# Transformer layer: self-attention, cross-attention, then routed top-2 expert feed-forward

A Trainium2 kernel in raw Bass, and a series of changes to it. Each change is traced through the code, then its result is given.

The kernel runs three stages in turn, self-attention, cross-attention and experts, on a residual `X` that stays in SBUF, with PSUM tensors allocated per stage. In cross-attention every engine walks the same step list through `walk`, and a `Count` object turns the steps already taken into semaphore values. For each of 13 key tiles the tensor engine writes scores into a two-buffer `ps_s`, adds the negated row maximum through `row_one` and `q_neg`, and the scalar engine exponentiates into `pexp`; projections, maxima and output products share the three banks of `ps_ring`, guarded by `filled` and `drained`. Operands are split into high and low float32r parts, and the projections and score products take three of the four cross terms. The expert stage transposes `X` tiles through `ps_x`, gates them, builds token lists with the GPSIMD and vector engines, and runs the experts on weights staged through the two `w_raw` buffers.

## The inputs

The reference program's inputs, by name, type and shape:

~~~text
x: float32 [4, 512, 256]
ctx_1024: float32 [4, 1601, 256]
L0_attn_in_proj_w: float32 [768, 256]
L0_attn_in_proj_b: float32 [768]
L0_attn_out_proj_w: float32 [256, 512]
L0_attn_out_proj_b: float32 [256]
L0_attn_dyn_w: float32 [240, 256]
L0_attn_dyn_b: float32 [240]
L0_xattn_w_q: float32 [256, 1024]
L0_xattn_w_kv: float32 [256, 2048]
L0_xattn_w_out: float32 [1024, 256]
L0_xattn_b_out: float32 [256]
L0_ffn_Wg: float32 [256, 8]
L0_ffn_W1: float32 [8, 256, 512]
L0_ffn_b1: float32 [8, 512]
L0_ffn_W2: float32 [8, 512, 256]
L0_ffn_b2: float32 [8, 256]
~~~

## The kernel

This version passes the check below. Parts that the changes do not touch are left out, as marked.

~~~python
from contextlib import ExitStack
import concourse.bass as bass
from concourse import mybir
P = 128
F32 = mybir.dt.float32
F32R = mybir.dt.float32r
U32 = mybir.dt.uint32
ALU = mybir.AluOpType
ACT = mybir.ActivationFunctionType
AX = mybir.AxisListType
B, N, E = 4, 512, 256
EC = E // P
NC = N // P
M = 1601
SH_, SD = 16, 16
TAPS, PAD_L = 15, 7
XH, XD = 16, 64
PAIRS = XH // 2
QUADS = XH // 4
MT = (M + P - 1) // P
M_LAST = M - (MT - 1) * P
CW = 402
KC0 = [0, CW, 2 * CW, M - CW]
NE, HID, TOPK = 8, 512, 2
HC = HID // P
QKV = 3 * E
DYN = SH_ * TAPS
ALLW = QKV + DYN
HALF = ALLW // 2
EPS = 1e-5
def sems(ctx, nc, names):
    return {n: ctx.enter_context(nc.semaphore(n)) for n in names.split()}
def need(eng, sem, value):
    if not isinstance(value, int) or value > 0:
        eng.wait_ge(sem, value)
def self_attention(nc, a, X, consts, loads, x1_hi, x1_lo):
    ident, ones, neghalf = consts["ident"], consts["ones"], consts["neghalf"]
    with ExitStack() as ctx:
        def sb(name, shape, dt=F32):
            return ctx.enter_context(nc.sbuf_tensor("sa_" + name, shape, dt))
# ... lines 41 to 77 left out
        ps_qkv = ctx.enter_context(nc.psum_tensor("ps_qkv", [P, 2, 2, 512], F32))
        ps_cat = ctx.enter_context(nc.psum_tensor("ps_cat", [P, 2, 512], F32))
        ps_out = ctx.enter_context(nc.psum_tensor("ps_out", [P, 512], F32))
        ps_x1 = ctx.enter_context(nc.psum_tensor("ps_x1", [P, 512], F32))
# ... lines 82 to 88 left out
        RSTD_AT = 2
# ... lines 90 to 202 left out
            def project(c, t):
                if t == 0:
                    pe.wait_ge(s["x_lo_done" if c > 0 else "x_hi_done"], c + 1)
                n = B * c + t
                for h in range(2):
                    if n < 2:
                        pe.wait_ge(s["fold_evac"], 2)
                        pe.wait_ge(s["w_hi_done"], h + 1)
                    else:
                        pe.wait_ge(s["qkv_ready"], 2 * (n - 2) + h + 1)
                    for q, (xx, ww) in enumerate(((xT_hi, w_hi), (xT_lo, w_hi), (xT_hi, w_lo))):
                        if n < 2 and q == 1:
                            pe.wait_ge(s["x_lo_done"], c + 1)
                        if n < 2 and q == 2:
                            pe.wait_ge(s["w_lo_done"], h + 1)
                        for k in range(EC):
                            nc.tensor.matmul(ps_qkv[:, n % 2, h, 0:HALF], xx[:, c % 2, k, t],
                                                   ww[:, k, h * HALF:(h + 1) * HALF],
                                                   start=q == 0 and k == 0, stop=False)
                    if n < 2:
                        pe.wait_ge(s["bias_ready"], 1)
                    nc.tensor.matmul(ps_qkv[:, n % 2, h, 0:HALF], sel[:], bias2[:, h * HALF:(h + 1) * HALF],
                                     start=False, stop=True).then_inc(s["qkv_mm"], 1)
# ... lines 226 to 315 left out
        def _(dve):
            done = [0]
            def link(ins):
                done[0] += 1
                ins.then_inc(s["step"], 1)
                dve.wait_ge(s["step"], done[0])
# ... lines 322 to 414 left out
            def normalise(c):
                dve.wait_ge(s["rstd_done"], c + 1)
                for t in range(B):
                    nc.vector.tensor_scalar(X[:, t * NC + c], y[:, t], mv[:, t, 0:1], rstd[:, t:t + 1],
                                            ALU.subtract, ALU.mult).then_inc(s["x1_done"], 1)
            def low_x1(c, t):
                n = B * c + t
# ... lines 422 to 424 left out
                nc.vector.tensor_tensor(x1s_lo[:, n % 2], ps_x1[:, 0:E].rearrange("p (k n) -> p k n", k=EC),
                                        x1s_hi[:, n % 2].bitcast(F32), ALU.subtract).then_inc(s["x1_lo_done"], 1)
            steps = dict(W=(split_out, 0), A=(attend, 0), M=(tap_maxima, 1), C=(low_cat, -1), R=(residual, -1),
                         V=(statistics, -1), N=(normalise, -1), X=(low_x1, -2))
            tap_maxima(0)
            run(steps, "A0 X0 C0 C1 A1 A2 X1 R0 C2 A3 W X2 R1 C3 X3 R2 A4 R3 V A5 M N")
RING = 3
RING_JOBS = ("K", "Q", "MX", "SH", "V", "RS", "OP")
NPB = 7
MX_BEFORE = (0, 0, 0, 0, 1, 0, 0, 1, 0, 0, 1, 0, 1)
MX_BEHIND = (0, 1, 1, 1, 1, 1, 1, 1, 1, 1, 1, 1, 1)
def pexp_buffer(t):
    return NPB - 1 if t == MT - 1 else t % (NPB - 1)
def maxima_of(p):
    return [[("MX", p, c, h, q) for h in range(2)] for c in range(4) for q in range(NC)]
def first_keys(p):
    return [("K", p, 0), ("Q", p), ("K", p, 1)]
# ... lines 442 to 452 left out
def block(p, more, maxima, tail):
    steps = []
    def some(k):
        for _ in range(k):
            if maxima:
                steps.extend(maxima.pop(0))
    for t in range(MT):
        some(MX_BEFORE[t])
        steps.append(("S", p, t))
        some(MX_BEHIND[t])
        before, behind = more.get(t, ((), ()))
        steps.extend(before)
        if t % 2 == 1 and t >= 3:
            steps += [("PV", p, t - 3), ("PV", p, t - 2)]
        steps.extend(behind)
    some(len(maxima))
    steps += [("PV", p, t) for t in range(MT - 3, MT)]
    return steps + tail
def chain(p, back):
    return {3: ([("RS", p)], []), 4: ([], [("R1", p, 0)]), 5: ([], [("R1", p, 1)]), 6: ([], [("R1", p, 2)]),
            7: ([], [("R1", p, 3), ("R2", p)]), 8: ([], [("R3", p), ("R4", p)]),
            9: ([], [("OP", p, 0, back), ("OP", p, 1, back)])}
def join(*parts):
    out = {}
    for part in parts:
# ... lines 478 to 480 left out
    return out
def one_round(first=False, batch_ends=False, last=False):
    own = {1: ([], [("K", 1, 2), ("K", 1, 3)])}
    loads = {0: ([], ([] if last else [("LDB",)]) + [("LDA",)]), 10: ([], [("WA",)])}
# ... lines 485 to 496 left out
class Count:
    def __init__(self, before, steps, prev):
        self.before, self.here, self.prev, self.jobs, self.njobs = before, {}, prev, {}, 0
        self.prologue = not prev
# ... lines 501 to 514 left out
    def start(self):
        self.njobs = 0
    def of(self, key):
        return self.before.get(key, 0) + self.here.get(key, 0)
    def slot(self):
        return self.njobs % RING
    def job(self, st):
        if st in self.jobs:
            slot, n = self.jobs[st]
            return slot, self.before.get("ring%d" % slot, 0) + n
        slot, n = self.prev[st]
        return slot, self.before.get("ring%d" % slot, 0) + n
# ... lines 527 to 531 left out
    def left(self):
        return {st: (slot, n - self.total["ring%d" % slot]) for st, (slot, n) in self.jobs.items()}
def walk(eng, handle):
    def run(i, steps, before, prev):
        n = Count(before, steps, prev)
        n.start()
        for st in steps:
            handle(i, n, st)
            n.take(st)
        return n
    opening = run(-1, first_round(), {}, {})
    inner, ending = one_round(), one_round(batch_ends=True)
    zero = run(0, one_round(first=True), opening.total, opening.left())
    left = zero.left()
    per_inner, per_ending = Count({}, inner, left).total, Count({}, ending, left).total
    def before(inners, endings):
        return {k: opening.total.get(k, 0) + zero.total.get(k, 0) + inners * per_inner.get(k, 0)
                + endings * per_ending.get(k, 0) for k in set(per_ending) | set(opening.total)}
    with eng.Fori(0, B - 1) as b:
        with eng.Fori(0, QUADS - 2) as j:
            run(QUADS * b + 1 + j, inner, before(3 * b + j, b), left)
        run(QUADS * b + 3, ending, before(3 * b + 2, b), left)
        run(QUADS * b + 4, inner, before(3 * b + 2, b + 1), left)
    with eng.Fori(0, QUADS - 2) as j:
        run(QUADS * (B - 1) + 1 + j, inner, before(3 * (B - 1) + j, B - 1), left)
    run(QUADS * B - 1, one_round(last=True), before(3 * B - 1, B - 1), left)
WA_W = EC * (P + P + 2 * P) + 2 * E
WB_W = EC * 2 * P
class FirstLoads:
    def __init__(self, nc, ctx):
        self.ctx_raw, self.wa_raw, self.wb_raw = (
            ctx.enter_context(nc.sbuf_tensor(n, shape, F32))
# ... lines 564 to 570 left out
def cross_attention(nc, a, X, consts, loads, x1_hi, x1_lo):
    ctx_raw, wa_raw, wb_raw = loads.ctx_raw, loads.wa_raw, loads.wb_raw
    ident, ones = consts["ident"], consts["ones"]
    with ExitStack() as ctx:
        def sb(name, shape, dt=F32):
            return ctx.enter_context(nc.sbuf_tensor("xa_" + name, shape, dt))
# ... lines 577 to 594 left out
        ps_s = ctx.enter_context(nc.psum_tensor("ps_s", [P, 2, 2, N], F32))
        ps_pv = ctx.enter_context(nc.psum_tensor("ps_pv", [P, N], F32))
        ps_ring = ctx.enter_context(nc.psum_tensor("ps_ring", [P, RING, 512], F32))
# ... lines 598 to 608 left out
        def w_b(t, part, k):
            return t[:, part * EC * P + k * P:part * EC * P + (k + 1) * P]
        def w_kq(hi, p, part, k):
            return w_a(wa_hi if hi else wa_lo, part, k) if p == 0 else w_b(wb_hi if hi else wb_lo, part, k)
        def w_out(t, p):
            at = EC * 4 * P + p * E
            return t[:, at:at + E]
        def rows(t):
            return M_LAST if t == MT - 1 else P
        def half(p64):
            return slice(0, XD) if p64 == 0 else slice(XD, P)
        def user_before(p, t):
            return p * MT + t - (MT if t == MT - 1 else NPB if t < NPB - 1 else NPB - 1)
        def adds_through(m):
            return m // MT * (MT - 1) + max(m % MT, 1)
        def next_batch(i):
            return (i + 1) // QUADS
        def pack_at(i):
            return i % QUADS
        @block.sync
        def _(sp):
            def handle(i, n, st):
                kind = st[0]
                if n.prologue and kind in ("LDC", "LDA", "LDB"):
                    return
                if kind == "LDC":
                    need(sp, s["ctx_lo_done"], n.of("CX"))
                    sp.dma_start(ctx_raw[:], a["ctxT"][bass.ds(next_batch(i), 1)]
                                 .rearrange("b (k p) m -> p (b k) m", p=P)).then_inc(s["ctx_in"], 16)
                elif kind == "LDA":
                    need(sp, s["wa_lo_done"], n.of("WA"))
                    sp.dma_start(wa_raw[:], a["pack_a"][bass.ds(pack_at(i), 1)].rearrange("b p w -> p (b w)"))\
                        .then_inc(s["wa_in"], 16)
                elif kind == "LDB":
                    need(sp, s["wb_lo_done"], n.of("WB"))
                    sp.dma_start(wb_raw[:], a["pack_b"][bass.ds(pack_at(i), 1)].rearrange("b p w -> p (b w)"))\
                        .then_inc(s["wb_in"], 16)
                elif kind == "X1":
                    if not n.prologue:
                        slot, c = n.job(("K", 1, 3))
                        sp.wait_ge(filled[slot], c)
                    for dst, src in ((xh, x1_hi), (xl, x1_lo)):
                        sp.dma_start(dst[:].bitcast(F32), src[bass.ds(next_batch(i), 1)]
                                     .rearrange("b p k n -> p (b k) n")).then_inc(s["x1_in"], 16)
            walk(sp, handle)
        @block.tensor
        def _(pe):
# ... lines 656 to 659 left out
            def project(out, terms):
                for q, (w, x) in enumerate(terms):
                    ins = nc.tensor.matmul(out, w, x, start=q == 0, stop=q == len(terms) - 1)
                return ins
            def handle(i, n, st):
                kind = st[0]
                if kind == "S":
                    p, t = st[1:]
                    if t == 0:
                        r, c = n.job(("SH", p))
                        pe.wait_ge(drained[r], c)
                    need(pe, s["exp_done"], n.of("S") - 1)
                    m, ms = rows(t), slice(t * P, t * P + rows(t))
                    for q, (kk, qq) in enumerate(((k_hi[p][:, ms], q_hi[p]), (k_lo[p][:, ms], q_hi[p]),
                                                  (k_hi[p][:, ms], q_lo[p]), (row_one[:, 0:m], q_neg[p]))):
                        for h in range(2):
                            ins = nc.tensor.matmul(ps_s[0:m, t_of(n), h, :], kk[half(h)], qq[half(h), :],
                                                   start=q == 0, stop=q == 3)
                    ins.then_inc(s["scores_ready"], 1)
                elif kind == "PV":
                    p, t = st[1:]
                    if t == 0:
                        need(pe, s["pv_copied"], n.of("COPY"))
                        if p == 0:
                            r, c = n.job(("V", MT - 1))
                            pe.wait_ge(drained[r], c)
                    pe.wait_ge(s["exp_done"], n.of("PV") + 1)
                    m, buf = rows(t), pexp_buffer(t)
                    for h in range(2):
                        at = (2 * p + h) * XD
                        ins = nc.tensor.matmul(ps_pv[half(h), :], v[0:m, t, at:at + XD], pexp[0:m, buf, h, :],
                                               start=t == 0, stop=t == MT - 1)
                    ins.then_inc(s["pv_done"], 1)
                elif kind == "K":
                    p, c = st[1:]
# ... lines 695 to 702 left out
                    terms = [(w_kq(wh, p, 0, k), (ctx_hi if ch else ctx_lo)[:, k, cols])
                             for wh, ch in ((1, 1), (0, 1), (1, 0)) for k in range(EC)]
                    project(ps_ring[:, r, 0:CW], terms).then_inc(filled[r], 1)
                elif kind == "Q":
                    p = st[1]
                    r = take_bank(n)
                    pe.wait_ge(s["x1_in"], 32 * n.of("X1"))
                    terms = [(w_kq(wh, p, 1, k), (xh if ch else xl)[:, k, :])
                             for wh, ch in ((1, 1), (0, 1), (1, 0)) for k in range(EC)]
                    project(ps_ring[:, r, :], terms).then_inc(filled[r], 1)
                elif kind == "MX":
                    p, c, h, q = st[1:]
# ... lines 715 to 720 left out
                    nc.tensor.matmul(ps_ring[:, r, 0:CW], q_hi[p][half(h), q * P:(q + 1) * P],
                                     k_hi[p][half(h), KC0[c]:KC0[c] + CW], start=True, stop=True)\
                        .then_inc(filled[r], 1)
                elif kind == "SH":
                    r = take_bank(n)
                    pe.wait_ge(s["shift_ready"], 2 * (n.of("SH") + 1))
                    for q in range(NC):
                        ins = nc.tensor.matmul(ps_ring[:, r, q * P:(q + 1) * P], negmax[:, q, :], ident[:],
                                               start=True, stop=True)
                    ins.then_inc(filled[r], 1)
                elif kind == "V":
                    t = st[1]
                    r = take_bank(n)
                    m, ms = rows(t), slice(t * P, t * P + rows(t))
                    terms = [((ctx_hi if ch else ctx_lo)[:, k, ms], w_a(wa_hi if wh else wa_lo, 2, k))
                             for wh, ch in ((1, 1), (0, 1), (1, 0)) for k in range(EC)]
                    project(ps_ring[0:m, r, 0:4 * XD], terms).then_inc(filled[r], 1)
                elif kind == "RS":
                    p = st[1]
                    r = take_bank(n)
                    pe.wait_ge(s["add_done"], n.of("ADD"))
                    for h in range(2):
                        ins = nc.tensor.matmul(ps_ring[half(h), r, :], ones[:, 0:XD], total[p][:, h, :],
                                               start=True, stop=True)
                    ins.then_inc(filled[r], 1)
                elif kind == "OP":
                    p, j = st[1:3]
                    r = take_bank(n)
                    pe.wait_ge(s["att_ready"], n.of("R4"))
                    for q in range(2):
                        cs = slice((2 * j + q) * P, (2 * j + q + 1) * P)
                        terms = [(att_hi[:, cs], w_out(wa_hi, p)), (att_lo[:, cs], w_out(wa_hi, p)),
                                 (att_hi[:, cs], w_out(wa_lo, p))]
                        ins = project(ps_ring[:, r, q * E:(q + 1) * E], terms)
                    ins.then_inc(filled[r], 1)
            def t_of(n):
                return n.here.get("S", 0) % 2
            pe.wait_ge(s["ones_set"], 1)
            walk(pe, handle)
        @block.scalar
        def _(act):
            def handle(i, n, st):
                kind = st[0]
                if kind == "S":
                    p, t = st[1:]
                    act.wait_ge(s["scores_ready"], n.of("S") + 1)
                    m, buf, prev = rows(t), pexp_buffer(t), user_before(p, t)
                    first = n.before.get("S", 0)
                    need(act, s["pv_done"], first + prev + 1)
                    need(act, s["add_done"], n.before.get("ADD", 0) + adds_through(prev))
                    nc.scalar.activation(pexp[0:m, buf], ps_s[0:m, (p * MT + t) % 2], ACT.Exp, scale=XD ** -0.5)\
                        .then_inc(s["exp_done"], 1)
                elif kind == "PV" and st[2] == MT - 1:
                    act.wait_ge(s["pv_done"], n.of("PV") + 1)
                    need(act, s["att_done"], n.of("R2"))
                    nc.scalar.copy(pv_sb[:], ps_pv[:]).then_inc(s["pv_copied"], 1)
                elif kind == "K":
                    p, c = st[1:]
                    r = n.slot()
                    act.wait_ge(filled[r], n.of("ring%d" % r) + 1)
                    skip = 3 * CW - KC0[3] if c == 3 else 0
                    nc.scalar.copy(k_hi[p][:, KC0[c] + skip:KC0[c] + CW], ps_ring[:, r, skip:CW])\
                        .then_inc(s["k_hi_done"], 1)
                elif kind == "Q":
                    p = st[1]
                    r = n.slot()
                    act.wait_ge(filled[r], n.of("ring%d" % r) + 1)
                    nc.scalar.copy(q_hi[p][:], ps_ring[:, r, :]).then_inc(s["q_hi_done"], 1)
                elif kind == "RS":
                    r = n.slot()
                    act.wait_ge(filled[r], n.of("ring%d" % r) + 1)
                    need(act, s["inv_ready"], n.of("R1"))
                    nc.scalar.copy(sums[:], ps_ring[:, r, :]).then_inc(drained[r], 1)
                elif kind == "R3":
                    act.wait_ge(s["att_done"], n.of("R3") + 1)
                    nc.scalar.copy(att_hi[:], att[:]).then_inc(s["att_hi_done"], 1)
                elif kind == "SH":
                    p = st[1]
                    r = n.slot()
                    act.wait_ge(filled[r], n.of("ring%d" % r) + 1)
                    nc.scalar.copy(q_neg[p][:], ps_ring[:, r, :]).then_inc(drained[r], 1)
                elif kind == "V":
                    t = st[1]
                    r = n.slot()
                    act.wait_ge(filled[r], n.of("ring%d" % r) + 1)
                    nc.scalar.copy(v[0:rows(t), t, :], ps_ring[0:rows(t), r, 0:4 * XD]).then_inc(drained[r], 1)
                elif kind == "CX":
                    k = st[1]
                    act.wait_ge(s["ctx_in"], 16 * n.of("LDC"))
                    if k == 0 and not n.prologue:
                        r, c = n.job(("K", 1, 3))
                        act.wait_ge(filled[r], c)
                    nc.scalar.copy(ctx_hi[:, k], ctx_raw[:, k]).then_inc(s["ctx_hi_done"], 1)
                elif kind == "WA":
                    act.wait_ge(s["wa_in"], 16 * n.of("LDA"))
                    nc.scalar.copy(wa_hi[:], wa_raw[:]).then_inc(s["wa_hi_done"], 1)
                elif kind == "WB":
                    act.wait_ge(s["wb_in"], 16 * n.of("LDB"))
                    nc.scalar.copy(wb_hi[:], wb_raw[:]).then_inc(s["wb_hi_done"], 1)
            walk(act, handle)
        def add(pool, n, st):
            p, t = st[1:]
            m, buf, b0 = rows(t), pexp_buffer(t), pexp_buffer(0)
            pool.wait_ge(s["exp_done"], n.of("PV") + 1)
            need(pool, s["add_done"], n.of("ADD"))
            first = pexp[0:m, b0] if t == 1 else total[p][0:m]
            nc.gpsimd.tensor_tensor(total[p][0:m], first, pexp[0:m, buf], ALU.add).then_inc(s["add_done"], 1)
        @block.gpsimd
        def _(pool):
            def handle(i, n, st):
                kind = st[0]
                if kind == "PV" and st[2] >= 1:
                    add(pool, n, st)
                elif kind == "CX" and st[1] == 0:
                    k = st[1]
                    pool.wait_ge(s["ctx_hi_done"], n.of("CX") + 1)
                    nc.gpsimd.tensor_tensor(ctx_lo[:, k], ctx_raw[:, k], ctx_hi[:, k].bitcast(F32), ALU.subtract)\
                        .then_inc(s["ctx_lo_done"], 1)
                elif kind == "WA":
                    pool.wait_ge(s["wa_hi_done"], n.of("WA") + 1)
                    nc.gpsimd.tensor_tensor(wa_lo[:], wa_raw[:], wa_hi[:].bitcast(F32), ALU.subtract)\
                        .then_inc(s["wa_lo_done"], 1)
                elif kind == "WB":
                    pool.wait_ge(s["wb_hi_done"], n.of("WB") + 1)
                    nc.gpsimd.tensor_tensor(wb_lo[:], wb_raw[:], wb_hi[:].bitcast(F32), ALU.subtract)\
                        .then_inc(s["wb_lo_done"], 1)
            walk(pool, handle)
        @block.vector
        def _(dve):
            nc.vector.memset(negmax[:], 0.0)
            nc.vector.memset(att[:], 0.0).then_inc(s["zero_set"], 1)
            dve.wait_ge(s["zero_set"], 1)
            for h in range(2):
                nc.vector.memset(att[h * XD:h * XD + 1, 0:P], 1.0).then_inc(s["zero_set"], 1)
            dve.wait_ge(s["zero_set"], 3)
            nc.vector.tensor_copy(row_one[:], att[:, 0:P]).then_inc(s["ones_set"], 1)
            def handle(i, n, st):
                kind = st[0]
                if kind == "CX" and st[1] == 1:
                    dve.wait_ge(s["ctx_hi_done"], n.of("CX") + 1)
                    nc.vector.tensor_tensor(ctx_lo[:, 1], ctx_raw[:, 1], ctx_hi[:, 1].bitcast(F32), ALU.subtract)\
                        .then_inc(s["ctx_lo_done"], 1)
                elif kind == "K":
                    p, c = st[1:]
                    r = n.slot()
                    skip = 3 * CW - KC0[3] if c == 3 else 0
                    cols = slice(KC0[c] + skip, KC0[c] + CW)
                    dve.wait_ge(s["k_hi_done"], n.of("K") + 1)
                    nc.vector.tensor_tensor(k_lo[p][:, cols], ps_ring[:, r, skip:CW],
                                            k_hi[p][:, cols].bitcast(F32), ALU.subtract).then_inc(drained[r], 1)
                elif kind == "Q":
                    p = st[1]
                    r = n.slot()
                    dve.wait_ge(s["q_hi_done"], n.of("Q") + 1)
                    nc.vector.tensor_tensor(q_lo[p][:], ps_ring[:, r, :], q_hi[p][:].bitcast(F32), ALU.subtract)\
                        .then_inc(drained[r], 1)
                elif kind == "MX":
                    p, c, h, q = st[1:]
                    r = n.slot()
                    dve.wait_ge(filled[r], n.of("ring%d" % r) + 1)
                    nc.vector.tensor_reduce(parts[:, h, q, c:c + 1], ps_ring[:, r, 0:CW], AX.X, ALU.max)\
                        .then_inc(drained[r], 1)
                elif kind == "SH":
                    p = st[1]
                    r, c = n.job(("MX", p, 3, 1, NC - 1))
                    dve.wait_ge(drained[r], c)
                    for h, col in ((0, 0), (1, XD)):
                        nc.vector.tensor_reduce(negmax[:, :, col:col + 1], parts[:, h], AX.X, ALU.max, negate=True)\
                            .then_inc(s["shift_ready"], 1)
                elif kind == "R1":
                    if st[2] == 0:
                        r, c = n.job(("RS", st[1]))
                        dve.wait_ge(drained[r], c)
                        need(dve, s["att_done"], n.of("R2"))
                    cs = slice(st[2] * N // 4, (st[2] + 1) * N // 4)
                    nc.vector.reciprocal(inv[:, cs], sums[:, cs]).then_inc(s["inv_ready"], 1)
                elif kind == "R2":
                    dve.wait_ge(s["inv_ready"], n.of("R1"))
                    dve.wait_ge(s["pv_copied"], n.of("R2") + 1)
                    need(dve, s["att_ready"], n.of("R4"))
                    nc.vector.tensor_tensor(att[:], pv_sb[:], inv[:], ALU.mult).then_inc(s["att_done"], 1)
                elif kind == "R4":
                    dve.wait_ge(s["att_hi_done"], n.of("R4") + 1)
                    nc.vector.tensor_tensor(att_lo[:], att[:], att_hi[:].bitcast(F32), ALU.subtract)\
                        .then_inc(s["att_ready"], 1)
                elif kind == "OP":
                    p, j, back = st[1:]
                    r = n.slot()
                    dve.wait_ge(filled[r], n.of("ring%d" % r) + 1)
                    xs = X[:, bass.ds((i - back) // QUADS * NC + 2 * j, 2), :].rearrange("p t e -> p (t e)")
                    nc.vector.tensor_tensor(xs, ps_ring[:, r, :], xs, ALU.add).then_inc(drained[r], 1)
            walk(dve, handle)
ASG = TOPK * B * NC
NBK = B * N * TOPK // P + NE - 1
YROWS = TOPK * B * N + NBK * P
def experts(nc, a, X, consts, out):
    ident, ones, neghalf = consts["ident"], consts["ones"], consts["neghalf"]
    T = B * NC
    BF16 = mybir.dt.bfloat16
    x2 = nc.dram_tensor("x2", [B * N, E], F32, kind="Internal").ap()
    ybuf = nc.dram_tensor("ybuf", [YROWS, E], F32, kind="Internal").ap()
    with ExitStack() as ctx:
        def sb(name, shape, dt=F32):
            return ctx.enter_context(nc.sbuf_tensor("ex_" + name, shape, dt))
        WW = EC * HID + HC * E
# ... lines 926 to 929 left out
        LO = 32
# ... lines 931 to 953 left out
        one_r = sb("one_r", [P, ASG, P], BF16)
        one_q = sb("one_q", [P, ASG, NBK], BF16)
        val_q = sb("val_q", [P, ASG, 2, NBK], BF16)
        iota = sb("iota", [P, P])
        iota_a = sb("iota_a", [P, ASG])
        col = sb("col", [P, 1])
        row_of, second = sb("row_of", [P, 1]), sb("second", [P, 1])
        spare = sb("spare", [P, NBK])
        full, wrap, pad = sb("full", [P, NBK]), sb("wrap", [P, NBK]), sb("pad", [P, NBK])
        gidx, sidx = sb("gidx", [P, NBK], U32), sb("sidx", [P, NBK], U32)
        past = sb("past", [P, NBK, NE])
        eid, eidi = sb("eid", [P, NBK]), sb("eidi", [P, NBK], U32)
        pick = sb("pick", [P, NBK], F32R)
        xg = sb("xg", [P, 3, E])
        xb_hi, xb_lo = sb("xb_hi", [P, 2, E], F32R), sb("xb_lo", [P, 2, E], F32R)
        sel = sb("sel", [P, 2, P], F32R)
        with ExitStack() as short:
            w_raw = [short.enter_context(nc.sbuf_tensor(f"ex_w_raw{p}", [P, WW + HC], F32)) for p in range(2)]
        h_hi, h_lo = sb("h_hi", [P, 2, HID], F32R), sb("h_lo", [P, 2, HID], F32R)
        h_f, y_sb = sb("h_f", [P, 2, HID]), sb("y_sb", [P, 3, E])
        back = w_hi[:, 0:4, :].bitcast(F32).rearrange("p a (b e) -> p (a b) e", e=E)
        ps_x = ctx.enter_context(nc.psum_tensor("ps_x", [P, 2, 512], F32))
        ps_h = ctx.enter_context(nc.psum_tensor("ps_h", [P, 2, HID], F32))
        ps_t = ctx.enter_context(nc.psum_tensor("ps_t", [P, 2, HID], F32))
        ps_y = ctx.enter_context(nc.psum_tensor("ps_y", [P, 2, 512], F32))
        s = sems(ctx, nc, "const_in w_in0 w_in1 w_hi_done w_lo_done var_ready rstd_half rstd_ready x_done x2_out xT_tr "
                          "xT_done gate_mm gate_sub gate_exp zero_set b1_tr b_hi_done b_ready consts_done mask_ready rank_mm "
                          "digits_ready one_q_done one_r_done val_done table_mm list_ready step "
                          "g_in0 g_in1 g_in2 s_out0 s_out1 s_out2 xb_tr xb_hi_done xb_done sel_done "
                          "h_mm h_copied h_tr h_hi_done h_done y_mm y_copied back_in0 back_in1 back_in2 back_in3 first_added "
                          "fvar frstd_half frstd fdone stored")
        w_in = [s["w_in0"], s["w_in1"]]
# ... lines 986 to 990 left out
        def tiles(b):
            return slice(NC * b, NC * (b + 1))
        @block.sync
        def _(sp):
            sp.dma_start(wg[:], a["Wg"].rearrange("(k p) e -> p k e", p=P)).then_inc(s["const_in"], 16)
            sp.dma_start(b2_raw[:], a["b2"]).then_inc(s["const_in"], 16)
            for p in range(2):
                sp.dma_start(w_raw[p][:], pack[p]).then_inc(w_in[p], 16)
            for b in range(B):
                sp.wait_ge(s["x_done"], NC * (b + 1))
                sp.dma_start(x2.rearrange("(t p) e -> p t e", p=P)[:, tiles(b), :], X[:, tiles(b), :])\
                    .then_inc(s["x2_out"], 16)
            for e in range(2, NE):
                sp.wait_ge(s["w_lo_done"], e - 1)
                sp.dma_start(w_raw[e % 2][:], pack[e]).then_inc(w_in[e % 2], 16)
            for r in range(3):
                sp.wait_ge(s_out[r], 16 * ((NBK - r + 2) // 3))
            for b in range(B):
                for j in range(TOPK):
                    src = ybuf[j * B * N + b * N:j * B * N + (b + 1) * N].rearrange("(t p) e -> p t e", p=P)
                    sp.dma_start(back[:, j * T + NC * b:j * T + NC * (b + 1), :], src).then_inc(back_in[b], 16)
            for b in range(B):
                sp.wait_ge(s["fdone"], NC * (b + 1))
                sp.dma_start(out[b].rearrange("(t p) e -> p t e", p=P), X[:, tiles(b), :]).then_inc(s["stored"], 16)
            sp.wait_ge(s["stored"], 16 * B)
        @block.gpsimd
        def _(pool):
# ... lines 1018 to 1020 left out
            nc.gpsimd.iota(col[:], pattern=[[0, 1]], base=1, channel_multiplier=1, allow_small_or_imprecise_dtypes=True)
            nc.gpsimd.iota(spare[:], pattern=[[P, NBK]], base=TOPK * B * N + 1, channel_multiplier=1,
                           allow_small_or_imprecise_dtypes=True)
            nc.gpsimd.iota(steps16[:], pattern=[[0, NE], [P, T]], base=0, channel_multiplier=0,
                           allow_small_or_imprecise_dtypes=True)
            nc.gpsimd.iota(row_of[:], pattern=[[0, 1]], base=0, channel_multiplier=1, allow_small_or_imprecise_dtypes=True)
            nc.gpsimd.affine_select(out=below[:], in_=ones[:], compare_op=ALU.is_gt, fill=0.0, base=0,
                                    pattern=[[1, P]], channel_multiplier=-1).then_inc(s["consts_done"], 1)
            for b in range(B):
                pool.wait_ge(s["var_ready"], b + 1)
                nc.gpsimd.tensor_scalar(rstd[:, tiles(b)], mv[:, tiles(b), 1], EPS, None, ALU.add)\
                    .then_inc(s["rstd_half"], 1)
                pool.wait_ge(s["rstd_half"], b + 1)
# ... lines 1034 to 1070 left out
        @block.tensor
        def _(pe):
            pe.wait_ge(s["const_in"], 32)
            def gate(t):
                pe.wait_ge(s["xT_done"], t + 1)
                for k in range(EC):
                    ins = nc.tensor.matmul(ps_t[:, 0, t * NE:(t + 1) * NE], xT_f[:, t % 2, k], wg[:, k],
                                           start=k == 0, stop=k == EC - 1)
                ins.then_inc(s["gate_mm"], 1)
            for t in range(T):
                pe.wait_ge(s["x_done"], t + 1)
                need(pe, s["xT_done"], t - 1)
                for k in range(EC):
# ... lines 1084 to 1157 left out
        def _(act):
            act.wait_ge(s["zero_set"], 1)
            nc.scalar.copy(bx[:], zero[:, 0:1].broadcast_to([P, HID + E]))
            act.wait_ge(s["const_in"], 32)
            def take_weights(e):
                act.wait_ge(w_in[e % 2], 16 * (e // 2 + 1))
                nc.scalar.copy(b1c[:, e], w_raw[e % 2][:, WW:WW + HC])
                nc.scalar.copy(w_hi[:, e], w_raw[e % 2][:, 0:WW]).then_inc(s["w_hi_done"], 1)
            take_weights(0)
            take_weights(1)
            for t in range(T):
                act.wait_ge(s["xT_tr"], t + 1)
                need(act, s["gate_mm"], t - 1)
                nc.scalar.copy(xT_f[:, t % 2].rearrange("p k n -> p (k n)"), ps_x[:, t % 2, 0:E]).then_inc(s["xT_done"], 1)
            act.wait_ge(s["gate_sub"], 1)
            nc.scalar.activation(probs[:], probs[:], ACT.Exp).then_inc(s["gate_exp"], 1)
            for e in range(2, NE):
                take_weights(e)
            nc.scalar.copy(bx[0:NE, HID:HID + E], b2_raw[:]).then_inc(s["b_hi_done"], 1)
            act.wait_ge(s["b1_tr"], 1)
            nc.scalar.copy(bx[0:NE, 0:HID], ps_y[0:NE, 1, :]).then_inc(s["b_hi_done"], 1)
            def take_x(q):
                act.wait_ge(s["xb_tr"], q + 1)
                need(act, s["h_mm"], q - 1)
                nc.scalar.copy(xb_hi[:, q % 2], ps_x[:, q % 2, 0:E]).then_inc(s["xb_hi_done"], 1)
                need(act, s["y_mm"], q - 1)
                nc.scalar.copy(sel[:, q % 2], pick[:, q:q + 1].bitcast(F32).broadcast_to([P, P])).then_inc(s["sel_done"], 1)
            def take_h(q):
                act.wait_ge(s["h_mm"], q + 1)
                need(act, s["h_tr"], q - 1)
                nc.scalar.copy(h_f[:, q % 2], ps_h[:, q % 2]).then_inc(s["h_copied"], 1)
            def high_h(q):
                act.wait_ge(s["h_tr"], q + 1)
                need(act, s["y_mm"], q - 1)
                nc.scalar.activation(h_hi[:, q % 2], ps_t[:, q % 2], ACT.Relu).then_inc(s["h_hi_done"], 1)
            act.wait_ge(s["list_ready"], 1)
            take_x(0)
            for q in range(NBK):
                take_h(q)
                if q + 1 < NBK:
                    take_x(q + 1)
                high_h(q)
        @block.vector
        def _(dve):
            done = [0]
            def link(ins):
                done[0] += 1
                ins.then_inc(s["step"], 1)
                dve.wait_ge(s["step"], done[0])
            nc.vector.memset(zero[:], 0.0).then_inc(s["zero_set"], 1)
            def statistics(t0, sem):
                for t in range(t0, t0 + NC):
# ... lines 1210 to 1214 left out
            def normalise(t0, sem):
                for t in range(t0, t0 + NC):
                    nc.vector.tensor_scalar(X[:, t], X[:, t], mv[:, t, 0:1], rstd[:, t:t + 1],
                                            ALU.subtract, ALU.mult).then_inc(sem, 1)
            def over_experts(x):
                return x.unsqueeze(2).broadcast_to([P, T, NE])
            for b in range(B):
                statistics(NC * b, s["var_ready"])
            for b in range(B):
                dve.wait_ge(s["rstd_ready"], b + 1)
                normalise(NC * b, s["x_done"])
            dve.wait_ge(s["gate_mm"], T)
            logits = ps_t[:, 0, 0:T * NE].rearrange("p (t e) -> p t e", e=NE)
            link(nc.vector.tensor_reduce(gred[:], logits, AX.X, ALU.max))
            nc.vector.tensor_tensor(probs[:], logits, over_experts(gred[:]), ALU.subtract).then_inc(s["gate_sub"], 1)
            dve.wait_ge(s["gate_exp"], 1)
            link(nc.vector.tensor_reduce(gred[:], probs[:], AX.X, ALU.add))
            link(nc.vector.reciprocal(gred[:], gred[:]))
            link(nc.vector.tensor_tensor(probs[:], probs[:], over_experts(gred[:]), ALU.mult))
            for t in range(T):
                ins = nc.vector.max(top[:, t], probs[:, t])
            link(ins)
            for t in range(T):
                ins = nc.vector.max_index(idx[:, t], top[:, t], probs[:, t])
            link(ins)
            dve.wait_ge(s["consts_done"], 1)
            nc.vector.tensor_scalar(second[:], row_of[:], float(LO), -float(LO), ALU.is_ge, ALU.mult)
            link(nc.vector.tensor_copy(idxf[:], idx[:]))
            nc.vector.tensor_tensor(row_of[:], row_of[:], second[:], ALU.add)
            for j in range(TOPK):
                ins = nc.vector.tensor_tensor(hot[:, j], iota[:, 0:NE].unsqueeze(1).broadcast_to([P, T, NE]),
                                              over_experts(idxf[:, :, j]), ALU.is_equal)
            link(ins)
            nc.vector.tensor_tensor(mask[:], hot[:, 0], hot[:, 1], ALU.add).then_inc(s["mask_ready"], 1)
            link(nc.vector.tensor_tensor(gred[:], top[:, :, 0], top[:, :, 1], ALU.add))
# ... lines 1250 to 1274 left out
            ROUND = 12582912.0
# ... lines 1276 to 1279 left out
            link(nc.vector.tensor_tensor(one_q[:], iota[:, 0:NBK].unsqueeze(1).broadcast_to([P, ASG, NBK]),
                                         quo[:].unsqueeze(2).broadcast_to([P, ASG, NBK]), ALU.is_equal))
            nc.vector.tensor_scalar(val_q[:, :, 0], one_q[:], col[:], None, ALU.mult).then_inc(s["val_done"], 1)
            nc.vector.tensor_tensor(val_q[:, :, 1], one_q[:], iota_a[:].unsqueeze(2).broadcast_to([P, ASG, NBK]), ALU.mult)\
                .then_inc(s["val_done"], 1)
# ... lines 1285 to 1304 left out
            nc.vector.tensor_copy(sidx[:], pad[:])
            nc.vector.tensor_scalar(gidx[:], wrap[:], 0.0, None, ALU.max).then_inc(s["list_ready"], 1)
            dve.wait_ge(s["b_hi_done"], 2)
            nc.vector.tensor_tensor(bx[LO:LO + NE, 0:HID], ps_y[0:NE, 1, :], bx[0:NE, 0:HID].bitcast(F32),
                                    ALU.subtract).then_inc(s["b_ready"], 1)
            nc.vector.tensor_tensor(bx[LO:LO + NE, HID:HID + E], b2_raw[:], bx[0:NE, HID:HID + E].bitcast(F32),
                                    ALU.subtract).then_inc(s["b_ready"], 1)
            def take_x(q):
                dve.wait_ge(s["xb_hi_done"], q + 1)
                need(dve, s["h_mm"], q - 1)
                nc.vector.tensor_tensor(xb_lo[:, q % 2], ps_x[:, q % 2, 0:E], xb_hi[:, q % 2].bitcast(F32), ALU.subtract)\
                    .then_inc(s["xb_done"], 1)
            def low_h(q):
                dve.wait_ge(s["h_hi_done"], q + 1)
                need(dve, s["y_mm"], q - 1)
                nc.vector.scalar_tensor_tensor(out=h_lo[:, q % 2], in0=ps_t[:, q % 2], scalar=0.0,
                                               in1=h_hi[:, q % 2].bitcast(F32), op0=ALU.max, op1=ALU.subtract)\
                    .then_inc(s["h_done"], 1)
# ... lines 1323 to 1348 left out
def build(nc, a, out):
    with ExitStack() as ctx:
        X = ctx.enter_context(nc.sbuf_tensor("X", [P, B * NC, E], F32))
        consts = {n: ctx.enter_context(nc.sbuf_tensor(n, [P, P], F32)) for n in ("ident", "ones", "neghalf")}
        x1_hi = nc.dram_tensor("x1_hi", [B, P, EC, N], F32, kind="Internal").ap()
        x1_lo = nc.dram_tensor("x1_lo", [B, P, EC, N], F32, kind="Internal").ap()
# ... lines 1355 to 1368 left out
    def rows(quad, pair):
        return o[(quad * 2 + pair) * P:(quad * 2 + pair + 1) * P]
# ... lines 1371 to 1388 left out
def kernel(**inputs):
# ... lines 1390 to 1394 left out
    for name, v in layout(inputs).items():
        v = np.ascontiguousarray(v)
        arrays["in_" + name] = v
        a[name] = nc.dram_tensor("in_" + name, v.shape, mybir.dt.from_np(v.dtype), kind="ExternalInput").ap()
    out = nc.dram_tensor("out", (B, N, E), F32, kind="ExternalOutput").ap()
# ... lines 1400 to 1403 left out
~~~

## The check

Each version is built for the chip and then run in the instruction-level simulator with its race detector on. The run must end, and the outputs must be finite and agree with the reference within bounds. A version can fail by a data race (a PSUM bank conflict among them), a semaphore race, a deadlock, NaN or inf, wrong values, a read of memory that it has not written, or a refusal by the build. The simulator fills memory that was never written with NaN and refuses most reads of bytes that still belong to an earlier tile.

## Change 1, to the kernel above

~~~diff
--- before.py
+++ after.py
@@ -850,9 +850,9 @@
             nc.vector.memset(negmax[:], 0.0)
             nc.vector.memset(att[:], 0.0).then_inc(s["zero_set"], 1)
             dve.wait_ge(s["zero_set"], 1)
-            for h in range(2):
-                nc.vector.memset(att[h * XD:h * XD + 1, 0:P], 1.0).then_inc(s["zero_set"], 1)
-            dve.wait_ge(s["zero_set"], 3)
+            for g in range(4):
+                nc.vector.memset(att[32 * g:32 * g + 1, 0:P], 1.0).then_inc(s["zero_set"], 1)
+            dve.wait_ge(s["zero_set"], 5)
             nc.vector.tensor_copy(row_one[:], att[:, 0:P]).then_inc(s["ones_set"], 1)
             def handle(i, n, st):
                 kind = st[0]
~~~

The change writes ones into four rows of `att` instead of two before `row_one` is copied from it, and raises the `zero_set` wait from 3 to 5. Two things are to be checked: whether rows 32 and 96 of `q_neg` are zero whenever the `S` matmuls read them, and whether the `zero_set` wait covers every memset of `att` before the copy.

`SH` multiplies `negmax[:, q, :]` by `ident`, so row r of `q_neg` is column r of `negmax`. The vector engine first clears all of `negmax`, and its reduces write only columns 0 and 64, from `((0, 0), (1, XD))`. Columns 32 and 96 keep 0.0. `SH` waits for `shift_ready`, the scalar copy into `q_neg` for `filled[r]`, and `S` at tile 0 for `drained[r]`. So in `half(0)` the new one at row 32 meets a zero, and in `half(1)` the one at row 96 does; each head's shift is still row 0 or row 64 alone.

The full memset of `att` adds 1 to `zero_set`, and the wait for 1 puts the ones after it. The memsets of rows 0, 32, 64 and 96 add 4. With five increments in all, `dve.wait_ge(s["zero_set"], 5)` passes only when every one has completed. The copy then raises `ones_set`, for which the tensor engine waits before `walk`. `R2` overwrites `att` only after `pv_copied`, which can rise only once that walk has begun, so the copy's source stays intact.

Verdict: it passes the check.

Result: the version passed the check.

## Change 2, on top of change 1

~~~diff
--- before.py
+++ after.py
@@ -459,6 +459,8 @@
     for t in range(MT):
         some(MX_BEFORE[t])
         steps.append(("S", p, t))
+        if t % 2 == 1 or t == MT - 1:
+            steps.append(("SX", p, t - t % 2))
         some(MX_BEHIND[t])
         before, behind = more.get(t, ((), ()))
         steps.extend(before)
@@ -617,6 +619,10 @@
             return M_LAST if t == MT - 1 else P
         def half(p64):
             return slice(0, XD) if p64 == 0 else slice(XD, P)
+        def buf_of(p, t):
+            return (p * MT + t) % 2
+        def shifted_with(t):
+            return (t,) if t == MT - 1 else (t, t + 1)
         def user_before(p, t):
             return p * MT + t - (MT if t == MT - 1 else NPB if t < NPB - 1 else NPB - 1)
         def adds_through(m):
@@ -665,17 +671,24 @@
                 kind = st[0]
                 if kind == "S":
                     p, t = st[1:]
+                    need(pe, s["exp_done"], n.of("S") - 1)
+                    m, ms = rows(t), slice(t * P, t * P + rows(t))
+                    for q, (kk, qq) in enumerate(((k_hi[p][:, ms], q_hi[p]), (k_lo[p][:, ms], q_hi[p]),
+                                                  (k_hi[p][:, ms], q_lo[p]))):
+                        for h in range(2):
+                            nc.tensor.matmul(ps_s[0:m, buf_of(p, t), h, :], kk[half(h)], qq[half(h), :],
+                                             start=q == 0, stop=False)
+                elif kind == "SX":
+                    p, t = st[1:]
                     if t == 0:
                         r, c = n.job(("SH", p))
                         pe.wait_ge(drained[r], c)
-                    need(pe, s["exp_done"], n.of("S") - 1)
-                    m, ms = rows(t), slice(t * P, t * P + rows(t))
-                    for q, (kk, qq) in enumerate(((k_hi[p][:, ms], q_hi[p]), (k_lo[p][:, ms], q_hi[p]),
-                                                  (k_hi[p][:, ms], q_lo[p]), (row_one[:, 0:m], q_neg[p]))):
-                        for h in range(2):
-                            ins = nc.tensor.matmul(ps_s[0:m, t_of(n), h, :], kk[half(h)], qq[half(h), :],
-                                                   start=q == 0, stop=q == 3)
-                    ins.then_inc(s["scores_ready"], 1)
+                    both = shifted_with(t)
+                    for g, (u, h) in enumerate((u, h) for u in both for h in range(2)):
+                        at, m = slice(32 * g, 32 * g + 32), rows(u)
+                        ins = nc.tensor.matmul(ps_s[0:m, buf_of(p, u), h, :], row_one[at, 0:m], q_neg[p][at, :],
+                                               start=False, stop=True)
+                    ins.then_inc(s["scores_ready"], len(both))
                 elif kind == "PV":
                     p, t = st[1:]
                     if t == 0:
@@ -753,23 +766,22 @@
                                  (att_hi[:, cs], w_out(wa_lo, p))]
                         ins = project(ps_ring[:, r, q * E:(q + 1) * E], terms)
                     ins.then_inc(filled[r], 1)
-            def t_of(n):
-                return n.here.get("S", 0) % 2
             pe.wait_ge(s["ones_set"], 1)
             walk(pe, handle)
         @block.scalar
         def _(act):
             def handle(i, n, st):
                 kind = st[0]
-                if kind == "S":
-                    p, t = st[1:]
-                    act.wait_ge(s["scores_ready"], n.of("S") + 1)
-                    m, buf, prev = rows(t), pexp_buffer(t), user_before(p, t)
+                if kind == "SX":
+                    p = st[1]
+                    act.wait_ge(s["scores_ready"], n.of("S"))
                     first = n.before.get("S", 0)
-                    need(act, s["pv_done"], first + prev + 1)
-                    need(act, s["add_done"], n.before.get("ADD", 0) + adds_through(prev))
-                    nc.scalar.activation(pexp[0:m, buf], ps_s[0:m, (p * MT + t) % 2], ACT.Exp, scale=XD ** -0.5)\
-                        .then_inc(s["exp_done"], 1)
+                    for t in shifted_with(st[2]):
+                        m, buf, prev = rows(t), pexp_buffer(t), user_before(p, t)
+                        need(act, s["pv_done"], first + prev + 1)
+                        need(act, s["add_done"], n.before.get("ADD", 0) + adds_through(prev))
+                        nc.scalar.activation(pexp[0:m, buf], ps_s[0:m, buf_of(p, t)], ACT.Exp, scale=XD ** -0.5)\
+                            .then_inc(s["exp_done"], 1)
                 elif kind == "PV" and st[2] == MT - 1:
                     act.wait_ge(s["pv_done"], n.of("PV") + 1)
                     need(act, s["att_done"], n.of("R2"))
@@ -884,8 +896,9 @@
                     p = st[1]
                     r, c = n.job(("MX", p, 3, 1, NC - 1))
                     dve.wait_ge(drained[r], c)
-                    for h, col in ((0, 0), (1, XD)):
-                        nc.vector.tensor_reduce(negmax[:, :, col:col + 1], parts[:, h], AX.X, ALU.max, negate=True)\
+                    for h in range(2):
+                        nc.vector.tensor_reduce(negmax[:, :, 32 * h::XD].rearrange("p q g -> p g q"),
+                                                parts[:, h].unsqueeze(1).broadcast_to([P, 2, NC, 4]), AX.X, ALU.max, negate=True)\
                             .then_inc(s["shift_ready"], 1)
                 elif kind == "R1":
                     if st[2] == 0:
~~~

The change moves the shift matmuls and the exponentials into `SX` steps covering up to two tiles, with 32-row slices of `row_one` and `q_neg`. Two things are to be checked: whether each `negmax` column group carries the head whose `ps_s` bank its slice is added to, and whether the `OP` matmuls have finished reading `wa_hi` before the scalar engine's `WA` copy overwrites it.

The reduce for head h writes `negmax[:, :, 32 * h::XD]`: columns 0 and 64 for head 0, 32 and 96 for head 1. `SX` enumerates (t, 0), (t, 1), (t + 1, 0), (t + 1, 1) as g = 0 to 3 and slices 32 rows from 32g, where `row_one` has its one. Since g % 2 equals h, each `ps_s` bank gets its own head's shift.

`chain` puts the `OP` jobs behind tile 9, and `loads` puts `WA` behind tile 10. In the version it starts from, the scalar engine took `S` of tile 10 in between and waited for `scores_ready` from matmuls issued after `OP`; matmuls complete in program order. Now `S` has no scalar branch, and tile 10 belongs to the `SX` behind tile 11's `S`.

The `SX` for tiles 8 and 9 precedes `OP`, and `WA` itself waits only for `wa_in`. `OP` waits for `att_ready`, which reaches back to the `R3` copy, before those exponentials. Nothing orders the `wa_hi` copy against `w_out(wa_hi, p)`, so weights still needed can be overwritten.

Verdict: it fails with a data race.

Result: the version failed with a data race.

~~~text
RaceCondition: Single-core race (core 0)
READ(xa_wa_hi) without proper synchronization with prior op WRITE(xa_wa_hi) which is Activation instruction #180, but this READ is only synchronized with Activation instructions through #177.
Prior Instruction I-7587 : ACT TensorCopy wait:S[wa_in]>=R[Activation_tmp_7584] out=[dt.float32r@xa_wa_hi_set:[[1536, 128], [1, 1536]]] in=[dt.float32@wa_raw_set:[[1536, 128], [1, 1536]]]  update:S[wa_hi_done]++1
Current Instruction I-3090 :  PE Matmult wait:S[att_ready]>=R[PE_tmp_3087] out=[dt.float32@ps_ring_set+512:[[1536, 128], [1, 256]]] in=[dt.float32r@xa_wa_hi_set+1280:[[1536, 128], [1, 256]], dt.float32r@xa_att_hi_set:[[512, 128], [1, 128]]] start_tensor_calc=True stop_tensor_calc=False tile_size=(128, 128) tile_position=(0, 0) 
  Fil
~~~

## Change 3, to the kernel above

~~~diff
--- before.py
+++ after.py
@@ -972,10 +972,11 @@
         h_hi, h_lo = sb("h_hi", [P, 2, HID], F32R), sb("h_lo", [P, 2, HID], F32R)
         h_f, y_sb = sb("h_f", [P, 2, HID]), sb("y_sb", [P, 3, E])
         back = w_hi[:, 0:4, :].bitcast(F32).rearrange("p a (b e) -> p (a b) e", e=E)
-        ps_x = ctx.enter_context(nc.psum_tensor("ps_x", [P, 2, 512], F32))
+        ps_x = ctx.enter_context(nc.psum_tensor("ps_x", [P, 2, E], F32))
         ps_h = ctx.enter_context(nc.psum_tensor("ps_h", [P, 2, HID], F32))
         ps_t = ctx.enter_context(nc.psum_tensor("ps_t", [P, 2, HID], F32))
         ps_y = ctx.enter_context(nc.psum_tensor("ps_y", [P, 2, 512], F32))
+        ps_g = ctx.enter_context(nc.psum_tensor("ps_g", [P, 512], F32))
         s = sems(ctx, nc, "const_in w_in0 w_in1 w_hi_done w_lo_done var_ready rstd_half rstd_ready x_done x2_out xT_tr "
                           "xT_done gate_mm gate_sub gate_exp zero_set b1_tr b_hi_done b_ready consts_done mask_ready rank_mm "
                           "digits_ready one_q_done one_r_done val_done table_mm list_ready step "
~~~

The change narrows each of the two slots of `ps_x` from 512 to `E` columns, so that both share one bank, and allocates `ps_g`, which no displayed line uses. Two things are to be checked: whether every access to `ps_x` stays within `E` columns of its slot, and whether the tensor engine's writes to one slot are kept apart from reads of the other.

`E` is 256. The scalar copy in the gating loop reads `ps_x[:, t % 2, 0:E]`, and both `take_x` functions read `ps_x[:, q % 2, 0:E]`. These are 256 columns from the slot's start, so they fit. The banks also fit: 1 + 2 + 2 + 2 + 1 = 8.

A slot is now 256 × 4 = 1024 bytes, so both slots are halves of one 2 KiB bank, where 512 columns gave each its own. The scalar engine waits for `xT_tr` to reach 1 and reads slot 0 on all 128 partitions. For tile 1 the tensor engine waits for `x_done` ≥ 2, raised by the vector engine, and for `need(pe, s["xT_done"], t - 1)`, which is a need of 0 and issues no wait. The write of slot 1 can therefore run during the read of slot 0; this loop's `need` first waits for that copy's `xT_done` at tile 2.

The Trainium skill's PSUM page says that two engines in one bank and quadrant collide, reads included and at disjoint columns too, with no arbitration. A chip would report a collision and the copy could be corrupt.

Verdict: it fails with a data race.

Result: the version failed with a data race.

~~~text
PsumBankConflict: PSUM bank conflict (core 0): Activation READ(ps_x) and the earlier PE WRITE(ps_x) both use PSUM bank 0, partitions 0-31, and nothing orders them: the earlier instruction is PE instruction #8506 and engine Activation is only synchronized with PE instructions through #8504. Two engines may not access one 2048-byte PSUM bank within the same 32-partition quadrant at the same time, reads included and whether or not their bytes overlap (here partitions 0-127 on PE and 0-127 on Activation): the bank is one single-ported RAM per partition and the hardware does not arbitrate. On trn2 the NEFF runs to completion and NRT reports TRAINIUM_NC_ERROR_TYPE_PSUM_COLLISION (NRT_EXEC_COMPLETED_WITH_ERR, code 1004), a colliding read can return corrupted data and a colliding Activation or DVE write is mostly dropped; measured for every pairing of a PE write, an Activation read or write and a DVE read or write in one block, clean across quadrants and across banks. Order the two with a semaphore wait, or put them on different banks. (neuron-cc's scheduler fences such pairs, in a pass concourse does not run; Tile serializes the accesses to each PSUM bank.)
[cut]
~~~
